# Segmented gated recurrence, output projection, layer norms and sign-weight GELU feed-forward

A Trainium2 kernel in Tile, and a series of changes to it. Each change is traced through the code, then its result is given.

Each 4096-step sequence is cut into 64 segments of 64 steps that advance together; 48 warm-up steps give each segment after the first its starting state, and `compare` and `count` check those states so that the `tc.If` branch can redo the recurrence serially when they disagree. Work after the recurrence runs in sixteen `Chunk` objects of 512 columns: TensorE does the gate, mix, projection, transpose and feed-forward matmuls, ScalarE the activations, VectorE the sums, residues and statistics, and GPSIMD the `bo_r` and `b2_r` adds and the power for the inverse deviation. Recurrence steps are interleaved with other matmuls by `emit`, which calls `next_steps` when the accumulated cost reaches `pace` and `ready()` holds. Inside `tc.manual_schedule(engines={ET.PE, ET.Activation, ET.DVE})` those three engines follow the order of the code, while tile dependencies and the slots of each tag decide when an instruction may start.

## The reference

~~~python
import numpy as np
import jax
import jax.numpy as jnp
def _softmax(x, axis=-1):
    return jax.nn.softmax(x, axis=axis)
def _gelu(x):
    return jax.nn.gelu(x, approximate=True)
def _silu(x):
    return jax.nn.silu(x)
def _sigmoid(x):
    return jax.nn.sigmoid(x)
def _layernorm(x, axis=-1, eps=1e-05):
    m = jnp.mean(x, axis=axis, keepdims=True)
    v = jnp.var(x, axis=axis, keepdims=True)
    return (x - m) / jnp.sqrt(v + eps)
def _scatter_add(tgt, idx, src, axis=0):
    return tgt.at[idx].add(src)
def _segment_sum(src, seg, n):
    return jax.ops.segment_sum(src, seg, n)
kernel_name = 'mk_seq_postln_d1_jaxref_r4_c9e7ab'
def setup_inputs(seed: int=0):
    np.random.seed(seed)
    _w = jnp.asarray
    def _L0_attn_setup():
        import jax, jax.numpy as jnp
        import numpy as np
        B, T, D_MODEL, D_STATE = (8, 512, 256, 64)
        key = jax.random.key(seed)
        ks = jax.random.split(key, 11)
        def lecun(k, shape):
            fan_in = shape[0]
            return jax.random.normal(k, shape, jnp.float32) / jnp.sqrt(jnp.float32(fan_in))
        return {'x': jax.random.normal(ks[0], (B, T, D_MODEL), jnp.float32), 'W_in': lecun(ks[1], (D_MODEL, D_STATE)), 'b_in': jnp.zeros((D_STATE,), jnp.float32), 'W_gate': lecun(ks[2], (D_MODEL, D_MODEL)), 'b_gate': jnp.zeros((D_MODEL,), jnp.float32), 'A': lecun(ks[3], (D_STATE, D_STATE)), 'Bm': lecun(ks[4], (D_STATE, D_STATE)), 'C': lecun(ks[5], (D_MODEL, D_STATE)), 'D': lecun(ks[6], (D_MODEL, D_STATE)), 'W_out': lecun(ks[7], (D_MODEL, D_MODEL)), 'b_out': jnp.zeros((D_MODEL,), jnp.float32)}
    _L0_attn_in = _L0_attn_setup()
    def _L0_ffn_setup():
        import jax, jax.numpy as jnp
        import numpy as np
        def _binarize(w):
            alpha = jax.lax.stop_gradient(jnp.mean(jnp.abs(w), axis=1, keepdims=True))
            bw = alpha * jnp.sign(w)
            return w + jax.lax.stop_gradient(bw - w)
        key = jax.random.key(seed)
        k1, k2, k3, k4, k5 = jax.random.split(key, 5)
        D, H = (256, 1024)
        x = jax.random.normal(k1, (64, 196, D), dtype=jnp.float32)
        w1 = jax.random.normal(k2, (H, D), dtype=jnp.float32) * 0.02
        b1 = jax.random.normal(k3, (H,), dtype=jnp.float32) * 0.02
        w2 = jax.random.normal(k4, (D, H), dtype=jnp.float32) * 0.02
        b2 = jax.random.normal(k5, (D,), dtype=jnp.float32) * 0.02
        return {'x': x, 'w1': w1, 'b1': b1, 'w2': w2, 'b2': b2}
    _L0_ffn_in = _L0_ffn_setup()
    _d = {'L0_attn_x': _L0_attn_in['x'], 'L0_attn_W_in': _L0_attn_in['W_in'], 'L0_attn_b_in': _L0_attn_in['b_in'], 'L0_attn_W_gate': _L0_attn_in['W_gate'], 'L0_attn_b_gate': _L0_attn_in['b_gate'], 'L0_attn_A': _L0_attn_in['A'], 'L0_attn_Bm': _L0_attn_in['Bm'], 'L0_attn_C': _L0_attn_in['C'], 'L0_attn_D': _L0_attn_in['D'], 'L0_attn_W_out': _L0_attn_in['W_out'], 'L0_attn_b_out': _L0_attn_in['b_out'], 'L0_ffn_w1': _L0_ffn_in['w1'], 'L0_ffn_b1': _L0_ffn_in['b1'], 'L0_ffn_w2': _L0_ffn_in['w2'], 'L0_ffn_b2': _L0_ffn_in['b2']}
    _x0 = _d['L0_attn_x']
    _d['L0_attn_x'] = jax.random.normal(jax.random.fold_in(jax.random.key(seed), 1), (2, 4096, 256), dtype=_x0.dtype)
    del _x0
    return _d
def reference(L0_attn_x, L0_attn_W_in, L0_attn_b_in, L0_attn_W_gate, L0_attn_b_gate, L0_attn_A, L0_attn_Bm, L0_attn_C, L0_attn_D, L0_attn_W_out, L0_attn_b_out, L0_ffn_w1, L0_ffn_b1, L0_ffn_w2, L0_ffn_b2):
    def _L0_attn_ref(x, W_in, b_in, W_gate, b_gate, A, Bm, C, D, W_out, b_out):
        import jax, jax.numpy as jnp
        import numpy as np
        B, T, D_MODEL, D_STATE = (8, 512, 256, 64)
        b, t, d_model = x.shape
        d_state = A.shape[0]
        u = x @ W_in + b_in
        g = jax.nn.sigmoid(x @ W_gate + b_gate)
        u_seq = jnp.swapaxes(u, 0, 1)
        g_seq = jnp.swapaxes(g, 0, 1)
        x_seq = jnp.swapaxes(x, 0, 1)
        def step(h_prev, inputs):
            u_t, g_t, x_t = inputs
            h_t = jnp.tanh(h_prev @ A + u_t @ Bm)
            y_t = h_t @ C.T + u_t @ D.T
            y_t = g_t * y_t + (1.0 - g_t) * x_t
            return (h_t, y_t)
        h0 = jnp.zeros((b, d_state), x.dtype)
        _, ys = jax.lax.scan(step, h0, xs=(u_seq, g_seq, x_seq))
        ys = jnp.swapaxes(ys, 0, 1)
        return ys @ W_out + b_out + x
    def _L0_ffn_ref(x, w1, b1, w2, b2):
        import jax, jax.numpy as jnp
        import numpy as np
        def _binarize(w):
            alpha = jax.lax.stop_gradient(jnp.mean(jnp.abs(w), axis=1, keepdims=True))
            bw = alpha * jnp.sign(w)
            return w + jax.lax.stop_gradient(bw - w)
        bw1 = _binarize(w1)
        h = jnp.einsum('bsd,hd->bsh', x, bw1) + b1
        h = jax.nn.gelu(h, approximate=False)
        bw2 = _binarize(w2)
        out = jnp.einsum('bsh,dh->bsd', h, bw2) + b2
        return out
    x = L0_attn_x
    x = _layernorm(x + _L0_attn_ref(x, L0_attn_W_in, L0_attn_b_in, L0_attn_W_gate, L0_attn_b_gate, L0_attn_A, L0_attn_Bm, L0_attn_C, L0_attn_D, L0_attn_W_out, L0_attn_b_out), axis=-1)
    x = _layernorm(x + _L0_ffn_ref(x, L0_ffn_w1, L0_ffn_b1, L0_ffn_w2, L0_ffn_b2), axis=-1)
    return x
_drawn_inputs = setup_inputs
def setup_inputs(seed=0):
    import zlib
    import numpy as np
    out = dict(_drawn_inputs(seed))
    spreads = {'L0_attn_b_in': (0.0, 0.52), 'L0_attn_b_gate': (0.0, 0.727), 'L0_attn_b_out': (0.0, 0.1)}
    factors = {'L0_ffn_b1': 8.0, 'L0_ffn_b2': 2.923}
    for name, (base, spread) in spreads.items():
        noise = np.random.default_rng([zlib.crc32(name.encode()), seed]).standard_normal(out[name].shape)
        drawn = base * np.exp(spread * noise) if base else spread * noise
        out[name] = jnp.asarray(drawn.astype(out[name].dtype))
    for name, factor in factors.items():
        out[name] = (out[name] * factor).astype(out[name].dtype)
    return out
~~~

## The kernel

This version passes the check below.

~~~python
from contextlib import ExitStack
import concourse.bass as bass
import concourse.tile as tile
from concourse import mybir
from concourse._compat import with_exitstack
from concourse.masks import make_identity
FP = mybir.dt.float32
FR = mybir.dt.float32r
I32 = mybir.dt.int32
AF = mybir.ActivationFunctionType
ALU = mybir.AluOpType
AX = mybir.AxisListType
PSUM = bass.MemoryType.PSUM
P = 128
B, T, DM, S, H = 2, 4096, 256, 64, 1024
KD = DM // P
KH = H // P
SEG = 64
L = T // SEG
WARM = 48
N = 512
HN = N // 2
SPC = N // SEG
NC = L // SPC
TB = N // P
EPS = 1e-5
TOL = 2.0**-20
TGB = 9
XTB = 8
OB = 1
ROWS = (slice(0, S), slice(S, P))
@with_exitstack
def gated_recurrence_then_binary_ffn(
    ctx: ExitStack,
    tc: tile.TileContext,
    x: bass.AP,
    xT: bass.AP,
    W_in: bass.AP,
    b_in: bass.AP,
    W_gate: bass.AP,
    b_gate: bass.AP,
    AB: bass.AP,
    CD: bass.AP,
    W_out: bass.AP,
    b_out: bass.AP,
    w1: bass.AP,
    w1T: bass.AP,
    b1: bass.AP,
    w2T: bass.AP,
    b2: bass.AP,
    out: bass.AP,
):
    nc = tc.nc
    cp = ctx.enter_context(tc.tile_pool(name="const", bufs=1))
    xp = ctx.enter_context(tc.tile_pool(name="xin", bufs=2))
    wk = ctx.enter_context(tc.tile_pool(name="work", bufs=2))
    sm = ctx.enter_context(tc.tile_pool(name="small", bufs=4))
    p_s = ctx.enter_context(tc.tile_pool(name="p_s", bufs=1, space=PSUM))
    p_m = ctx.enter_context(tc.tile_pool(name="p_m", bufs=1, space=PSUM))
    p_1 = ctx.enter_context(tc.tile_pool(name="p_1", bufs=3, space=PSUM))
    p_2 = ctx.enter_context(tc.tile_pool(name="p_2", bufs=1, space=PSUM))
    st = [cp.tile([P, L + 1, SEG], FP, name=f"st{b}") for b in range(B)]
    h_of = [st[b][ROWS[b]] for b in range(B)]
    u_of = [st[b][ROWS[1 - b]] for b in range(B)]
    w_in = cp.tile([P, KD, S], FP, name="w_in")
    ab = cp.tile([P, B, S], FP, name="ab")
    cd = cp.tile([P, B, DM], FP, name="cd")
    w_gate = cp.tile([P, KD, DM], FP, name="w_gate")
    w_out = cp.tile([P, KD, DM], FP, name="w_out")
    sg1 = cp.tile([P, KD, H], FR, name="sg1")
    sg2 = cp.tile([P, KH, DM], FR, name="sg2")
    bin_c = cp.tile([P, 1], FP, name="bin_c")
    bg_c = cp.tile([P, KD], FP, name="bg_c")
    b1_c = cp.tile([P, KH], FP, name="b1_c")
    al1 = cp.tile([P, KH], FP, name="al1")
    al2 = wk.tile([P, 2, DM], FP, tag="y", name="al2", bufs=1)
    bo_r = cp.tile([P, DM], FP, name="bo_r")
    b2_r = cp.tile([P, DM], FP, name="b2_r")
    al2_r = cp.tile([P, DM], FP, name="al2_r")
    ident = cp.tile([P, P], FP, name="ident")
    ones = cp.tile([P, P], FP, name="ones")
    neg_half = cp.tile([P, TB], FP, name="neg_half")
    cnt = cp.tile([P, 2], FP, name="cnt")
    flag = cp.tile([1, 1], I32, name="flag")
    flag_f = cp.tile([1, 1], FP, name="flag_f")
    x_tiles = {}
    def load_xT(b, c):
        x_tiles[b, c] = xp.tile([P, KD, N], FP, tag="xt", name=f"xt{b}_{c}", bufs=XTB)
        nc.sync.dma_start(out=x_tiles[b, c], in_=xT[b, c])
    u_order = [(i + (L - WARM) // SPC) % NC for i in range(NC)]
    nc.scalar.dma_start(out=w_in, in_=W_in)
    for k in range(KD):
        for b in range(B):
            c = u_order[0]
            if k == 0:
                x_tiles[b, c] = xp.tile([P, KD, N], FP, tag="xt", name=f"xt{b}_{c}", bufs=XTB)
            nc.sync.dma_start(out=x_tiles[b, c][:, k, :], in_=xT[b, c][:, k, :])
    nc.scalar.dma_start(out=bin_c, in_=b_in)
    nc.scalar.dma_start(out=ab, in_=AB)
    nc.scalar.dma_start(out=bg_c, in_=b_gate)
    nc.scalar.dma_start(out=w_gate, in_=W_gate)
    for b in range(B):
        nc.gpsimd.memset(h_of[b][:, L - WARM, :], 0.0)
        nc.gpsimd.memset(h_of[b][:, 0, 0:1], 0.0)
    nc.gpsimd.memset(ones, 1.0)
    nc.gpsimd.memset(neg_half, -0.5)
    make_identity(nc, ident)
    nc.scalar.activation(flag_f, neg_half[0:1, 0:1], AF.Gelu)
    nc.vector.tensor_scalar(bg_c, bg_c, 0.5, None, ALU.mult)
    def u_chunk(c):
        ps = p_1.tile([P, N], FP, tag="h", name=f"ps_u{c}")
        for k in range(KD):
            for i in range(2):
                for b in range(B):
                    nc.tensor.matmul(
                        ps[ROWS[1 - b], bass.ts(i, HN)],
                        w_in[:, k, :],
                        x_tiles[b, c][:, k, bass.ts(i, HN)],
                        start=k == 0 and i == 0,
                        stop=k == KD - 1,
                        skip_group_check=True,
                    )
                if k == KD - 1 and i == 1:
                    for b in range(B):
                        r = ROWS[1 - b]
                        nc.vector.tensor_scalar(
                            u_of[b][:, bass.ts(c, SPC), :].rearrange("p j k -> p (j k)"),
                            ps[r, :],
                            bin_c[r, :],
                            None,
                            ALU.add,
                        )
                yield
    p_h = p_s.tile([P, SEG], FP, name="ps_s")
    def steps(j):
        for b in range(B):
            nc.tensor.matmul(
                p_h[ROWS[b], :], ab[:, b, :], st[b][:, j, :], start=True, stop=True
            )
        for b in range(B):
            nc.scalar.activation(h_of[b][:, j + 1, :], p_h[ROWS[b], :], AF.Tanh)
    def first_states():
        for b in range(B):
            nc.scalar.copy(h_of[b][:, 0, 1:SEG], h_of[b][:, L, 0 : SEG - 1])
    def compare():
        d = cp.tile([P, SEG - 1], FP, name="d")
        for b in range(B):
            r = ROWS[b]
            nc.vector.tensor_sub(d[r, :], h_of[b][:, L, 0 : SEG - 1], h_of[b][:, 0, 1:SEG])
        nc.vector.tensor_mul(d, d, d)
        nc.vector.tensor_scalar(d, d, TOL * TOL, None, ALU.is_le)
        nc.vector.tensor_reduce(cnt[:, 0:1], d, AX.X, ALU.add)
    def count():
        ps = p_1.tile([P, N], FP, tag="h", name="ps_cnt")
        nc.tensor.matmul(ps[0:1, 0:1], ones[:, 0:1], cnt[:, 0:1], start=True, stop=True)
        nc.vector.tensor_copy(flag, ps[0:1, 0:1])
    def load_weights():
        nc.sync.dma_start(out=cd, in_=CD)
        nc.sync.dma_start(out=w_out, in_=W_out)
        nc.sync.dma_start(out=bo_r, in_=b_out.partition_broadcast(P))
        nc.sync.dma_start(out=b2_r, in_=b2.partition_broadcast(P))
        nc.sync.dma_start(out=b1_c, in_=b1)
    def halve_weights():
        nc.vector.tensor_scalar(w_out, w_out, 0.5, None, ALU.mult)
        nc.vector.tensor_scalar(bo_r, bo_r, 0.5, None, ALU.mult)
    def signs(dst, src, nm):
        for i in range(2):
            neg = wk.tile([P, N], FP, tag="xlo", name=f"neg{nm}_{i}")
            nc.vector.tensor_scalar(neg, src[:, bass.ts(i, N)], 0.0, None, ALU.is_lt)
            nc.vector.scalar_tensor_tensor(
                dst[:, bass.ts(i, N)], src[:, bass.ts(i, N)], 0.0, neg, ALU.is_gt, ALU.subtract
            )
    w_tiles = {}
    def load_w(n):
        half = bass.ts(n % 2, KH // 2)
        if n < 2:
            t = wk.tile([P, H], FP, tag="h", name=f"w1t{n}")
            nc.sync.dma_start(out=t, in_=w1T[:, n, :])
            t2 = wk.tile([P, KH // 2, DM], FP, tag="xhi", name=f"w1n{n}")
            nc.sync.dma_start(out=t2, in_=w1[:, half, :])
            w_tiles[n] = t, t2
        else:
            t = wk.tile([P, KH // 2, DM], FP, tag="h", name=f"w2t{n}")
            nc.sync.dma_start(out=t, in_=w2T[:, half, :])
            w_tiles[n] = t, None
    def prepare_w(n):
        half = bass.ts(n % 2, KH // 2)
        t, t2 = w_tiles[n]
        if n < 2:
            nc.vector.tensor_reduce(al1[:, half], t2, AX.X, ALU.add, apply_absolute_value=True)
            nc.vector.tensor_scalar(al1[:, half], al1[:, half], 1.0 / DM, None, ALU.mult)
            signs(sg1[:, n, :], t, f"a{n}")
        else:
            nc.vector.tensor_reduce(
                al2[:, n % 2, :],
                t.rearrange("p j d -> p d j"),
                AX.X,
                ALU.add,
                apply_absolute_value=True,
            )
            signs(
                sg2[:, half, :].rearrange("p j d -> p (j d)"),
                t.rearrange("p j d -> p (j d)"),
                f"b{n}",
            )
    def mean_w2():
        ps = p_1.tile([P, N], FP, tag="h", name="ps_al2")
        for i in range(2):
            nc.tensor.matmul(ps[:, :DM], ones, al2[:, i, :], start=i == 0, stop=i == 1)
        nc.vector.tensor_scalar(al2_r, ps[:, :DM], 1.0 / H, None, ALU.mult)
        yield
    def stats(r, name, blocks=range(TB)):
        cut = slice(blocks[0], blocks[-1] + 1)
        bs = sm.tile([P, TB, 6], FP, tag="bs", name=f"bs_{name}")
        mv = sm.tile([P, TB, 2], FP, tag="mv", name=f"mv_{name}")
        rs = sm.tile([P, TB], FP, tag="rs", name=f"rs_{name}")
        for i in blocks:
            nc.vector.bn_stats(bs[:, i, :], r[:, i, :])
        for i in blocks:
            nc.vector.bn_aggr(mv[:, i, :], bs[:, i, :])
        nc.vector.tensor_scalar(rs[:, cut], mv[:, cut, 1], EPS, None, ALU.add)
        nc.gpsimd.tensor_tensor(rs[:, cut], rs[:, cut], neg_half[:, cut], ALU.pow)
        return mv, rs
    waiting = None
    def later(what, *args):
        if waiting is None:
            what(*args)
        else:
            waiting.append((what, args))
    class Chunk:
        def __init__(self, b, c, name, at=lambda a, b, c: a[b, c], x_tile=None):
            self.b, self.c, self.nm, self.at, self.xt = b, c, name, at, x_tile
        def load_x(self):
            self.xt = xp.tile([P, KD, N], FP, tag="xt", name=f"xt_{self.nm}", bufs=XTB)
            nc.sync.dma_start(out=self.xt, in_=self.at(xT, self.b, self.c))
        def load(self):
            b, c, nm = self.b, self.c, self.nm
            self.hu = xp.tile([P, N], FP, tag="hu", name=f"hu{nm}", bufs=3)
            for r, src in (
                (ROWS[b], h_of[b][:, bass.ds(c * SPC + 1, SPC), :]),
                (ROWS[1 - b], u_of[b][:, bass.ds(c * SPC, SPC), :]),
            ):
                nc.sync.dma_start(out=self.hu[r, :], in_=src.rearrange("p j k -> p (j k)"))
            self.xn = xp.tile([P, TB, DM], FP, tag="xn", name=f"xn{nm}", bufs=4)
            nc.sync.dma_start(out=self.xn, in_=self.at(x, b, c))
            nc.gpsimd.tensor_tensor(
                self.xn, self.xn, bo_r.unsqueeze(1).to_broadcast([P, TB, DM]), ALU.add
            )
        def gate(self):
            self.t = wk.tile([P, KD, N], FP, tag="tg", name=f"tg{self.nm}", bufs=TGB)
            for m in range(KD):
                ps = p_1.tile([P, N], FP, tag="h", name=f"ps_g{self.nm}_{m}")
                for k in range(KD):
                    for i in range(2):
                        nc.tensor.matmul(
                            ps[:, bass.ts(i, HN)],
                            w_gate[:, k, bass.ts(m, P)],
                            self.xt[:, k, bass.ts(i, HN)],
                            start=k == 0 and i == 0,
                            stop=k == KD - 1,
                            skip_group_check=True,
                        )
                        if k == KD - 1 and i == 1:
                            later(self.tanh, m, ps)
                        yield
        def tanh(self, m, ps):
            nc.scalar.activation(
                self.t[:, m, :], ps, AF.Tanh, bias=bg_c[:, m : m + 1], scale=0.5
            )
        def mix(self):
            nm, xt_ = self.nm, self.xt
            ps = p_m.tile([P, KD, N], FP, tag="m", name=f"ps_y{nm}")
            for m in range(KD):
                nc.tensor.matmul(
                    ps[:, m, :], cd[:, self.b, bass.ts(m, P)], self.hu, start=True, stop=True
                )
                if m < KD - 1:
                    yield
            d = wk.tile([P, KD, N], FP, tag="y", name=f"d{nm}", bufs=1)
            nc.vector.tensor_sub(d, ps, xt_)
            nc.vector.scalar_tensor_tensor(d, self.t, 1.0, d, ALU.add, ALU.mult)
            y = self.y = self.t
            nc.vector.scalar_tensor_tensor(y, xt_, 2.0, d, ALU.mult, ALU.add)
            yield
        def project(self, half, pool=p_m, tag="m"):
            nm = self.nm
            if half == 0:
                self.ps_z = pool.tile([P, TB, DM], FP, tag=tag, name=f"ps_z{nm}")
            last = (half + 1) * TB // 2 - 1
            for i in range(half * TB // 2, last + 1):
                for k in range(KD):
                    nc.tensor.matmul(
                        self.ps_z[:, i, :],
                        self.y[:, k, bass.ts(i, P)],
                        w_out[:, k, :],
                        start=k == 0,
                        stop=k == KD - 1,
                    )
                if i < last:
                    yield
            if half == 1:
                x1 = self.x1 = self.xn
                nc.vector.scalar_tensor_tensor(x1, self.xn, 2.0, self.ps_z, ALU.mult, ALU.add)
                self.st1 = stats(x1, f"a{nm}")
            yield
        def norm(self):
            mv, rs = self.st1
            nm = sm.tile([P, TB], FP, tag="nm", name=f"nm_{self.nm}")
            nc.vector.scalar_tensor_tensor(nm, mv[:, :, 0], -1.0, rs, ALU.mult, ALU.mult)
            for i in range(TB):
                r = self.x1[:, i, :]
                nc.scalar.activation(r, r, AF.Identity, bias=nm[:, i : i + 1], scale=rs[:, i : i + 1])
            yield
        def turn(self):
            nm = self.nm
            ps = p_m.tile([P, KD, N], FP, tag="m", name=f"ps_t{nm}")
            for k in range(KD):
                for i in range(TB):
                    nc.tensor.transpose(
                        ps[:, k, bass.ts(i, P)], self.x1[:, i, bass.ts(k, P)], ident
                    )
            self.hi = wk.tile([P, KD, N], FR, tag="xhi", name=f"xhi{nm}")
            self.lo = wk.tile([P, KD, N], FR, tag="xlo", name=f"xlo{nm}")
            nc.scalar.copy(self.hi, ps)
            nc.vector.tensor_sub(self.lo, ps, self.hi.bitcast(FP))
            nc.gpsimd.tensor_tensor(
                self.x1, self.x1, b2_r.unsqueeze(1).to_broadcast([P, TB, DM]), ALU.add
            )
            self.h = {}
            yield
        def up(self, g):
            nm = f"{self.nm}_{g}"
            h = wk.tile([P, 2, N], FP, tag="h", name=f"h{nm}")
            for i in range(2):
                j = 2 * g + i
                ps = p_1.tile([P, N], FP, tag="h", name=f"ps_h{nm}_{i}")
                for n, (k, part) in enumerate((k, p) for k in range(KD) for p in (self.hi, self.lo)):
                    nc.tensor.matmul(
                        ps,
                        sg1[:, k, bass.ts(j, P)],
                        part[:, k, :],
                        start=n == 0,
                        stop=n == 2 * KD - 1,
                    )
                nc.scalar.activation(
                    h[:, i, :],
                    ps,
                    AF.Gelu,
                    bias=b1_c[:, j : j + 1],
                    scale=al1[:, j : j + 1],
                )
                if i == 0:
                    yield
            hi = wk.tile([P, 2, N], FR, tag="hhi", name=f"hhi{nm}", bufs=3)
            nc.scalar.copy(hi, h)
            self.h[g] = h, hi
            yield
        def low(self, g):
            h, hi = self.h[g]
            lo = wk.tile([P, 2, N], FR, tag="hlo", name=f"hlo{self.nm}_{g}", bufs=3)
            nc.vector.tensor_sub(lo, h, hi.bitcast(FP))
            self.h[g] = hi, lo
            yield
        def down_part(self, j, tb):
            for part in self.h[j // 2]:
                nc.tensor.matmul(
                    self.ps_o[:, tb, :],
                    part[:, j % 2, bass.ts(tb, P)],
                    sg2[:, j, :],
                    start=j == 0 and part is self.h[j // 2][0] and tb % 2 == 0,
                    stop=j == KH - 1 and part is self.h[j // 2][1],
                    skip_group_check=True,
                )
        def scale(self, blocks=range(TB)):
            cut = slice(blocks[0], blocks[-1] + 1)
            self.o = wk.tile([P, TB, DM], FP, tag="o", name=f"o{self.nm}_{blocks[0]}", bufs=OB)
            row = al2_r.unsqueeze(1).to_broadcast([P, len(blocks), DM])
            nc.vector.tensor_tensor(self.o[:, cut, :], self.ps_o[:, cut, :], row, ALU.mult)
        def add(self, blocks=range(TB)):
            cut = slice(blocks[0], blocks[-1] + 1)
            nc.vector.tensor_add(self.x1[:, cut, :], self.x1[:, cut, :], self.o[:, cut, :])
            self.st2 = stats(self.x1, f"b{self.nm}_{blocks[0]}", blocks)
            yield
        def store(self, blocks=range(TB), of=None):
            cut = slice(blocks[0], blocks[-1] + 1)
            mv, rs = of or self.st2
            for i in blocks:
                r = self.x1[:, i, :]
                nc.vector.tensor_scalar(
                    r, r, mv[:, i, 0:1], rs[:, i : i + 1], ALU.subtract, ALU.mult
                )
            nc.sync.dma_start(
                out=self.at(out, self.b, self.c)[:, cut, :], in_=self.x1[:, cut, :]
            )
            yield
        def down(self, g):
            nm = self.nm
            if g == 0:
                self.ps_o = p_2.tile([P, TB, DM], FP, tag="o", name=f"ps_o{nm}")
            for i in range(2):
                for tb in range(TB):
                    self.down_part(2 * g + i, tb)
                if i == 0:
                    yield
            if g == KH // 2 - 1:
                self.scale()
            yield
        def down_end(self):
            for tb in range(TB):
                one = range(tb, tb + 1)
                for j in range(KH // 2, KH):
                    self.down_part(j, tb)
                self.scale(one)
                before = self.st2 if tb > 0 else None
                yield from self.add(one)
                if tb > 0:
                    yield from self.store(range(tb - 1, tb), before)
            yield from self.store(one)
        def redo(self):
            self.load_x()
            self.load()
            for what, n in (("gate", 0), ("mix", 0), ("project", 2), ("norm", 0), ("turn", 0)):
                for args in [(i,) for i in range(n)] or [()]:
                    for _ in getattr(self, what)(*args):
                        pass
            for g in range(KH // 2):
                for what in (self.up, self.low, self.down):
                    for _ in what(g):
                        pass
            for what in (self.add, self.store):
                for _ in what():
                    pass
    ch = [Chunk(b, c, f"{b}_{c}") for c in range(NC) for b in range(B)]
    COST = {"u": 430, "gate": 430, "mix": 860, "project": 860, "turn": 860, "up": 860, "down": 860}
    plan = [("warm", j) for j in range(L - WARM, L)] + [("main", j) for j in range(L)]
    done = 0
    since = 0
    have_u = set()
    def ready():
        return done < len(plan) and plan[done][1] // SPC in have_u
    def next_steps():
        nonlocal done
        kind, j = plan[done]
        if kind == "main" and j == 0:
            first_states()
        steps(j)
        done += 1
        if done == len(plan):
            compare()
        for what, args in waiting or ():
            what(*args)
        if waiting:
            waiting.clear()
    def emit(what, pieces, pace=2800):
        nonlocal since
        for _ in pieces:
            since += COST.get(what, 0)
            if since >= pace:
                since = min(since - pace, pace // 2)
                if ready():
                    next_steps()
    def do(i, what, *args, pace=2800):
        if not 0 <= i < len(ch):
            return
        if what == "load":
            need = WARM + (ch[i].c + 1) * SPC
            while done < need:
                next_steps()
            ch[i].load()
        elif what == "load_x":
            ch[i].load_x()
        else:
            emit(what, getattr(ch[i], what)(*args), pace)
    def do_u(c, pace):
        emit("u", u_chunk(c), pace)
        have_u.add(c)
    def do_gate(i, pace):
        ch[i].xt = ch[i].xt or x_tiles[ch[i].b, ch[i].c]
        emit("gate", ch[i].gate(), pace)
    def load_both(c):
        for b in range(B):
            load_xT(b, c)
    ET = mybir.EngineType
    with tc.manual_schedule(engines={ET.PE, ET.Activation, ET.DVE}):
        waiting = []
        load_both(3)
        do_u(2, 1 << 30)
        since = 0
        for n, (c, gates, load) in enumerate(
            [
                (3, (4,), (0,)),
                (4, (5,), (4, 5)),
                (5, (0,), (1,)),
                (6, (1,), (6,)),
                (7, (2,), (7,)),
                (0, (3,), ()),
                (1, (), ()),
            ]
        ):
            for m in load:
                load_both(m)
            if n == 1:
                load_weights()
            if 1 <= n < 5:
                load_w(n - 1)
            if n == 3:
                halve_weights()
            if 3 <= n < 7:
                prepare_w(n - 3)
            if n == 0:
                do_gate(gates[0], 583)
                do_u(c, 583)
            else:
                do_u(c, 583)
                for g in gates:
                    do_gate(g, 583)
        do(6, "load_x")
        do(7, "load_x")
        do(8, "load_x")
        do(0, "load")
        do(1, "load")
        do_gate(6, 583)
        emit("", mean_w2())
        do(0, "mix", pace=800)
        do_gate(7, 583)
        do(1, "mix", pace=800)
        do(0, "project", 0, pace=800)
        do(0, "project", 1, pace=800)
        do(1, "project", 0, p_2, "o", pace=800)
        do(1, "project", 1, pace=800)
        do_gate(8, 583)
        while waiting:
            next_steps()
        waiting = None
        do(0, "norm")
        do(2, "load")
        do(0, "turn", pace=800)
        for i in (4, 5):
            do(i, "load_x")
        for c in range(len(ch)):
            do(c + 6, "load_x")
            do(c, "up", 0)
            do(c, "low", 0)
            do(c - 1, "down", 2)
            do(c + 3, "load")
            do(c + 1, "norm")
            do(c + 2, "mix")
            do(c, "up", 1)
            do(c - 1, "down", 3)
            do(c + 1, "turn")
            do(c, "low", 1)
            do(c - 1, "add")
            if c >= 4:
                do(c + 5, "gate")
            do(c, "up", 2)
            do(c, "low", 2)
            do(c - 1, "store")
            do(c, "down", 0)
            do(c + 2, "project", 0)
            do(c, "up", 3)
            do(c, "down", 1)
            do(c, "low", 3)
            do(c + 2, "project", 1)
            if c == len(ch) - 4:
                count()
        do(len(ch) - 1, "down_end")
    hs = [cp.tile([P, L + 1], FP, name=f"hs{b}") for b in range(B)]
    met = nc.values_load(flag, min_val=0, max_val=B * S * (SEG - 1))
    with tc.If(met < B * S * (SEG - 1)):
        for b in range(B):
            nc.vector.memset(hs[b][ROWS[b], L : L + 1], 0.0)
        with tc.For_i(0, SEG, 1) as k:
            for b in range(B):
                nc.vector.tensor_copy(hs[b][ROWS[b], 0:1], hs[b][ROWS[b], L : L + 1])
                nc.vector.tensor_copy(
                    hs[b][ROWS[1 - b], 0:L].unsqueeze(2), u_of[b][:, 0:L, bass.ds(k, 1)]
                )
            for j in range(L):
                for b in range(B):
                    nc.tensor.matmul(
                        p_h[ROWS[b], 0:1], ab[:, b, :], hs[b][:, j : j + 1], start=True, stop=True
                    )
                for b in range(B):
                    nc.scalar.activation(hs[b][ROWS[b], j + 1 : j + 2], p_h[ROWS[b], 0:1], AF.Tanh)
            for b in range(B):
                nc.vector.tensor_copy(
                    h_of[b][:, 1 : L + 1, bass.ds(k, 1)], hs[b][ROWS[b], 1 : L + 1].unsqueeze(2)
                )
        for b in range(B):
            with tc.For_i(0, NC, 1) as c:
                again = Chunk(b, c, f"{b}_s", lambda a, b, c: a[b, bass.ds(c, 1)].squeeze(0))
                again.redo()
def kernel(**inputs):
    import numpy as np
    import concourse.bacc as bacc
    from concourse.bass_utils import run_bass_kernel_spmd
    v = {k.removeprefix("L0_"): np.asarray(a) for k, a in inputs.items()}
    rows = lambda a, n: np.ascontiguousarray(a.reshape(n, P, -1).transpose(1, 0, 2))
    both = lambda a, b: np.stack([np.concatenate([a, b], 0), np.concatenate([b, a], 0)], 1)
    xs = v["attn_x"].reshape(B, SEG, L, DM).transpose(0, 2, 1, 3).reshape(B, NC, N, DM)
    arrays = {
        "x": xs.reshape(B, NC, TB, P, DM).transpose(0, 1, 3, 2, 4),
        "xT": xs.reshape(B, NC, N, KD, P).transpose(0, 1, 4, 3, 2),
        "W_in": rows(v["attn_W_in"], KD),
        "b_in": np.concatenate([v["attn_b_in"]] * 2).reshape(P, 1),
        "W_gate": rows(v["attn_W_gate"], KD),
        "b_gate": v["attn_b_gate"].reshape(KD, P).T,
        "AB": both(v["attn_A"], v["attn_Bm"]),
        "CD": both(v["attn_C"].T, v["attn_D"].T),
        "W_out": rows(v["attn_W_out"], KD),
        "b_out": v["attn_b_out"],
        "w1": rows(v["ffn_w1"], KH),
        "w1T": rows(v["ffn_w1"].T, KD),
        "b1": v["ffn_b1"].reshape(KH, P).T,
        "w2T": rows(v["ffn_w2"].T, KH),
        "b2": v["ffn_b2"],
    }
    arrays = {f"in_{k}": np.ascontiguousarray(a) for k, a in arrays.items()}
    nc = bacc.Bacc("TRN2", target_bir_lowering=False, num_devices=1)
    args = [
        nc.dram_tensor(k, a.shape, mybir.dt.from_np(a.dtype), kind="ExternalInput").ap()
        for k, a in arrays.items()
    ]
    args.append(nc.dram_tensor("out_y", (B, NC, P, TB, DM), FP, kind="ExternalOutput").ap())
    with tile.TileContext(nc) as tc:
        gated_recurrence_then_binary_ffn(tc, *args)
    r = run_bass_kernel_spmd(nc, [arrays], core_ids=[0])
    y = r.results[0]["out_y"].transpose(0, 1, 3, 2, 4).reshape(B, L, SEG, DM)
    return np.ascontiguousarray(y.transpose(0, 2, 1, 3).reshape(B, T, DM))
~~~

## The check

Each version is built for the chip and then run in the instruction-level simulator with its race detector on. The run must end, and the outputs must be finite and agree with the reference within bounds. A version can fail by a data race (a PSUM bank conflict among them), a semaphore race, a deadlock, NaN or inf, wrong values, a read of memory that it has not written, or a refusal by the build. The simulator fills memory that was never written with NaN and refuses most reads of bytes that still belong to an earlier tile. Tile gives a tile its slot at its first write; tiles of one tag take their slots in the order in which the code first writes them, while other ready work may be reordered; a deadlock over slots is found when the kernel is built.

## Change 1, to the kernel above

~~~diff
--- before.py
+++ after.py
@@ -447,6 +447,9 @@
         done += 1
         if done == len(plan):
             compare()
+        if done == WARM + SPC:
+            for b in range(B):
+                ch[b].load()
         for what, args in waiting or ():
             what(*args)
         if waiting:
@@ -480,6 +483,7 @@
     def load_both(c):
         for b in range(B):
             load_xT(b, c)
+    EARLY = 500
     ET = mybir.EngineType
     with tc.manual_schedule(engines={ET.PE, ET.Activation, ET.DVE}):
         waiting = []
@@ -493,8 +497,8 @@
                 (5, (0,), (1,)),
                 (6, (1,), (6,)),
                 (7, (2,), (7,)),
-                (0, (3,), ()),
-                (1, (), ()),
+                (0, (), ()),
+                (1, (3,), ()),
             ]
         ):
             for m in load:
@@ -508,33 +512,31 @@
             if 3 <= n < 7:
                 prepare_w(n - 3)
             if n == 0:
-                do_gate(gates[0], 583)
-                do_u(c, 583)
+                do_gate(gates[0], EARLY)
+                do_u(c, EARLY)
             else:
-                do_u(c, 583)
+                do_u(c, EARLY)
                 for g in gates:
-                    do_gate(g, 583)
-        do(6, "load_x")
-        do(7, "load_x")
-        do(8, "load_x")
-        do(0, "load")
-        do(1, "load")
-        do_gate(6, 583)
-        emit("", mean_w2())
-        do(0, "mix", pace=800)
-        do_gate(7, 583)
-        do(1, "mix", pace=800)
-        do(0, "project", 0, pace=800)
-        do(0, "project", 1, pace=800)
-        do(1, "project", 0, p_2, "o", pace=800)
-        do(1, "project", 1, pace=800)
-        do_gate(8, 583)
+                    do_gate(g, EARLY)
+        for i in (6, 7, 8):
+            do(i, "load_x")
+        do_gate(6, EARLY)
+        assert done >= WARM + SPC
+        do(0, "mix", pace=850)
+        do_gate(7, 850)
+        do(1, "mix", pace=850)
+        do(0, "project", 0, p_2, "o", pace=850)
+        do(0, "project", 1, pace=850)
+        do(1, "project", 0, pace=850)
+        do(0, "norm")
+        do(1, "project", 1, pace=850)
+        do_gate(8, 850)
         while waiting:
             next_steps()
         waiting = None
-        do(0, "norm")
         do(2, "load")
-        do(0, "turn", pace=800)
+        do(0, "turn", pace=850)
+        emit("", mean_w2())
         for i in (4, 5):
             do(i, "load_x")
         for c in range(len(ch)):
~~~

The change loads the first two chunks inside `next_steps`, reorders the opening gates, projections and norm, alters their pacing, and emits `mean_w2` after `turn`. Two things are to be checked: whether `al2` has had its last read before `mix` first writes `d` in the single `y` slot, and whether `h_of`, `u_of` and the halved `bo_r` are written before `ch[b].load()` reads them.

`al2` and `d` share tag `y` with `bufs=1`. `prepare_w(2)` writes `al2` at `n == 5`, so it holds the only slot until both matmuls of `mean_w2` have read it. `tc.manual_schedule` keeps PE and VectorE in code order, and on PE those matmuls now stand behind `mix` of chunk 0, gate 7, `mix` of chunk 1, the projections and `turn`.

PE fills chunk 0's `ps` in the one slot of tag `m`. Its reader, `nc.vector.tensor_sub(d, ps, xt_)`, needs a `y` slot, and 1 of 1 is `al2`'s. PE passes gate 7 and reaches `mix` of chunk 1, whose `ps` needs tag `m`; 1 of 1 belongs to chunk 0 until that `tensor_sub` has run. PE stops, `mean_w2` stays behind it, `al2` is never released, and the circle is closed.

For the other place, `done == WARM + SPC` is 56: main steps 0 to 7 have written `h_of` 1 to 8, `ready()` demanded `u` chunk 0 from `n == 5`, and `halve_weights()` came at `n == 3`. Those reads are ordered.

Verdict: it deadlocks.

Result: the version deadlocked.

~~~text
DeadlockException: Deadlock detected!
Tile xn0_2_1089 (needed by I-1090, InstDMACopy from kernel.py::245) is waiting for a slot of tag 'xn' of pool 'xin' (bufs=4); all of that tag's slots are held by xn0_0_597, xn0_1_835, xn1_0_603, xn1_1_886.
Tile d0_0_667 (needed by I-668, InstTensorTensor from kernel.py::280) is waiting for a slot of tag 'y' of pool 'work' (bufs=1); all of that tag's slots are held by al2_92.
Tile hu0_2_1086 (needed by I-1088, InstDMACopy from kernel.py::243) is waiting for a slot of tag 'hu' of pool 'xin' (bufs=3); all of that tag's slots are held by hu0_1_832, hu1_0_600, hu1_1_883.
Tile ps_y1_0_704 (needed by I-705, InstMatmult from kernel.py::274) is waiting for a slot of tag 'm' of pool 'p_m' (bufs=1); all of that tag's slots are held by ps_y0_0_660.
[cut]
~~~

## Change 2, to the kernel above

~~~diff
--- before.py
+++ after.py
@@ -73,7 +73,7 @@
     bg_c = cp.tile([P, KD], FP, name="bg_c")
     b1_c = cp.tile([P, KH], FP, name="b1_c")
     al1 = cp.tile([P, KH], FP, name="al1")
-    al2 = wk.tile([P, 2, DM], FP, tag="y", name="al2", bufs=1)
+    al2 = wk.tile([P, 2, DM], FP, tag="hlo", name="al2", bufs=3)
     bo_r = cp.tile([P, DM], FP, name="bo_r")
     b2_r = cp.tile([P, DM], FP, name="b2_r")
     al2_r = cp.tile([P, DM], FP, name="al2_r")
@@ -447,6 +447,9 @@
         done += 1
         if done == len(plan):
             compare()
+        if done == WARM + SPC:
+            for b in range(B):
+                ch[b].load()
         for what, args in waiting or ():
             what(*args)
         if waiting:
@@ -480,6 +483,7 @@
     def load_both(c):
         for b in range(B):
             load_xT(b, c)
+    EARLY = 500
     ET = mybir.EngineType
     with tc.manual_schedule(engines={ET.PE, ET.Activation, ET.DVE}):
         waiting = []
@@ -493,8 +497,8 @@
                 (5, (0,), (1,)),
                 (6, (1,), (6,)),
                 (7, (2,), (7,)),
-                (0, (3,), ()),
-                (1, (), ()),
+                (0, (), ()),
+                (1, (3,), ()),
             ]
         ):
             for m in load:
@@ -508,33 +512,31 @@
             if 3 <= n < 7:
                 prepare_w(n - 3)
             if n == 0:
-                do_gate(gates[0], 583)
-                do_u(c, 583)
+                do_gate(gates[0], EARLY)
+                do_u(c, EARLY)
             else:
-                do_u(c, 583)
+                do_u(c, EARLY)
                 for g in gates:
-                    do_gate(g, 583)
-        do(6, "load_x")
-        do(7, "load_x")
-        do(8, "load_x")
-        do(0, "load")
-        do(1, "load")
-        do_gate(6, 583)
-        emit("", mean_w2())
-        do(0, "mix", pace=800)
-        do_gate(7, 583)
-        do(1, "mix", pace=800)
-        do(0, "project", 0, pace=800)
-        do(0, "project", 1, pace=800)
-        do(1, "project", 0, p_2, "o", pace=800)
-        do(1, "project", 1, pace=800)
-        do_gate(8, 583)
+                    do_gate(g, EARLY)
+        for i in (6, 7, 8):
+            do(i, "load_x")
+        do_gate(6, EARLY)
+        assert done >= WARM + SPC
+        do(0, "mix", pace=850)
+        do_gate(7, 850)
+        do(1, "mix", pace=850)
+        do(0, "project", 0, p_2, "o", pace=850)
+        do(0, "project", 1, pace=850)
+        do(1, "project", 0, pace=850)
+        do(0, "norm")
+        do(1, "project", 1, pace=850)
+        do_gate(8, 850)
         while waiting:
             next_steps()
         waiting = None
-        do(0, "norm")
         do(2, "load")
-        do(0, "turn", pace=800)
+        do(0, "turn", pace=850)
+        emit("", mean_w2())
         for i in (4, 5):
             do(i, "load_x")
         for c in range(len(ch)):
~~~

The change moves `al2` to the `hlo` tag, loads the first two chunks inside `next_steps`, reorders and repaces the opening, and emits `mean_w2` after `turn`. Two things are to be checked: whether `h_of`, `u_of` and the halved `bo_r` are written before `ch[b].load()` reads them, and whether `al2` keeps its `hlo` slot until `mean_w2` without blocking a `lo` tile.

`ch[b].load()` fires at `done == 56`: 48 warm steps and main steps 0 to 7, which wrote `h_of` 1 to 8, the range it reads. `ready()` held main step 0 until `have_u` contained chunk 0, at `n == 5`; `halve_weights()` ran at `n == 3`. With pieces of 430 and pace 500, `emit` fires on four pieces in five. The warm steps finish at `n == 5`, nine firings of `n == 6` give 57 and gate 6 gives 64, so `assert done >= WARM + SPC` holds.

`al2` takes one of three `hlo` slots at `n == 5`. The two matmuls of `mean_w2` read it after `turn` of chunk 0, before the loop whose `low` writes the first `lo`. Later `lo` tiles peak at three: groups 2 and 3 of one chunk with group 0 of the next, or groups 0, 1 and 2 before `down` 0.

Tag `y` now serves `d` alone. Chunk 0's `d` is last read by the `scalar_tensor_tensor` that writes `y`, and its `tensor_sub` frees slot `m` for chunk 1. `al2_r` is ready before `scale` reads it.

Verdict: it passes the check.

Result: the version passed the check.

## Change 3, on top of change 2

~~~diff
--- before.py
+++ after.py
@@ -25,8 +25,8 @@
 TB = N // P
 EPS = 1e-5
 TOL = 2.0**-20
-TGB = 9
-XTB = 8
+TGB = 10
+XTB = 7
 OB = 1
 ROWS = (slice(0, S), slice(S, P))
 @with_exitstack
@@ -73,7 +73,7 @@
     bg_c = cp.tile([P, KD], FP, name="bg_c")
     b1_c = cp.tile([P, KH], FP, name="b1_c")
     al1 = cp.tile([P, KH], FP, name="al1")
-    al2 = wk.tile([P, 2, DM], FP, tag="hlo", name="al2", bufs=3)
+    al2 = wk.tile([P, 2, DM], FP, tag="y", name="al2", bufs=1)
     bo_r = cp.tile([P, DM], FP, name="bo_r")
     b2_r = cp.tile([P, DM], FP, name="b2_r")
     al2_r = cp.tile([P, DM], FP, name="al2_r")
@@ -227,6 +227,9 @@
             what(*args)
         else:
             waiting.append((what, args))
+            if len(waiting) > 1:
+                what, args = waiting.pop(0)
+                what(*args)
     class Chunk:
         def __init__(self, b, c, name, at=lambda a, b, c: a[b, c], x_tile=None):
             self.b, self.c, self.nm, self.at, self.xt = b, c, name, at, x_tile
~~~

The change sets `TGB` to 10 and `XTB` to 7, returns `al2` to the `y` tag, and makes `later` run its oldest entry once two wait. Two things are to be checked: whether seven `xt` slots cover every x tile still to be read when `load_x` writes another, and whether `mean_w2` reads `al2` before `mix` needs the single `y` slot for `d`.

When `for i in (6, 7, 8)` loads, the x tiles still to be read are the four of column chunks 0 and 1, kept for `mix` of chunks 0 to 3; the others were last read by `u_chunk` and by gates 4 and 5. Four and three make seven. Chunks 4 and 5 reuse what gates 6 and 7 have read, and the loop keeps chunks `c + 2` to `c + 6`, five tiles. Seven slots cover the reads.

`al2` holds the single `y` slot from `prepare_w(2)` until the matmuls of `mean_w2`, which PE, kept in code order by `tc.manual_schedule`, meets only after `turn` of chunk 0. `mix` of chunk 0 comes first: `nc.vector.tensor_sub(d, ps, xt_)` wants that slot and waits. Chunk 0's `ps` therefore keeps the one slot of tag `m`. PE passes gate 7 and stops at chunk 1's `mix`, which needs that `m` slot. `mean_w2` is behind it, so `al2` is never released.

The early call in `later` moves only a ScalarE `tanh`, and `TGB` governs only `tg`. Neither opens this circle of two single slots.

Verdict: it deadlocks.

Result: the version deadlocked.

~~~text
DeadlockException: Deadlock detected!
Tile xn0_2_1089 (needed by I-1090, InstDMACopy from kernel.py::248) is waiting for a slot of tag 'xn' of pool 'xin' (bufs=4); all of that tag's slots are held by xn0_0_597, xn0_1_835, xn1_0_603, xn1_1_886.
Tile d0_0_667 (needed by I-668, InstTensorTensor from kernel.py::283) is waiting for a slot of tag 'y' of pool 'work' (bufs=1); all of that tag's slots are held by al2_92.
Tile hu0_2_1086 (needed by I-1088, InstDMACopy from kernel.py::246) is waiting for a slot of tag 'hu' of pool 'xin' (bufs=3); all of that tag's slots are held by hu0_1_832, hu1_0_600, hu1_1_883.
Tile ps_y1_0_704 (needed by I-705, InstMatmult from kernel.py::277) is waiting for a slot of tag 'm' of pool 'p_m' (bufs=1); all of that tag's slots are held by ps_y0_0_660.
[cut]
~~~
